# A change to a kernel

A Trainium2 kernel in raw Bass. Each change is traced through the code before it is run; then its result is given, and at the end why.

## The inputs

From the reference program:

~~~python
kernel_name = 'mk_xattn_ffn_d4_seqx_r8_5fcd25'
~~~

The reference program's inputs, by name, type and shape:

~~~text
x: float32 [8, 100, 128]
ctx_1024: float32 [8, 1444, 128]
mask_BxS2_bk0: bool [8, 1444]
mask_BxSxS2_if1: int32 [8, 100, 1444]
L0_xattn_Wq: float32 [128, 128]
L0_xattn_bq: float32 [128]
L0_xattn_Wkv: float32 [256, 128]
L0_xattn_bkv: float32 [256]
L0_xattn_gq: float32 [16, 8]
L0_xattn_gk: float32 [16, 8]
L0_xattn_Wo: float32 [128, 128]
L0_xattn_bo: float32 [128]
L0_ffn_gate_w: float32 [8, 128]
L0_ffn_w13_weight: float32 [8, 512, 128]
L0_ffn_w2_weight: float32 [8, 128, 256]
L1_xattn_Wq: float32 [128, 1024]
L1_xattn_Wk: float32 [128, 1024]
L1_xattn_Wv: float32 [128, 1024]
L1_xattn_Wo: float32 [1024, 128]
L1_ffn_Wq: float32 [128, 2560]
L1_ffn_Wkv: float32 [128, 5120]
L1_ffn_Ws: float32 [128, 40]
L1_ffn_Wd: float32 [128, 40]
L1_ffn_Wo: float32 [64, 640]
L2_xattn_Wq: float32 [128, 128]
L2_xattn_bq: float32 [128]
L2_xattn_Wk: float32 [128, 128]
L2_xattn_bk: float32 [128]
L2_xattn_Wv: float32 [128, 128]
L2_xattn_bv: float32 [128]
L2_xattn_Wo: float32 [128, 128]
L2_xattn_bo: float32 [128]
L2_ffn_gate_w: float32 [16, 128]
L2_ffn_w1: float32 [16, 128, 64]
L2_ffn_w3: float32 [16, 128, 64]
L2_ffn_w2: float32 [16, 64, 128]
L3_xattn_Wq: float32 [128, 128]
L3_xattn_bq: float32 [128]
L3_xattn_Wk: float32 [128, 128]
L3_xattn_bk: float32 [128]
L3_xattn_Wv: float32 [128, 128]
L3_xattn_bv: float32 [128]
L3_xattn_Wo: float32 [128, 128]
L3_xattn_bo: float32 [128]
L3_ffn_w_gate: float32 [128, 8]
L3_ffn_c_fc: float32 [8, 128, 384]
L3_ffn_c_proj: float32 [8, 192, 128]
~~~

## The kernel

This version passes the check below. Parts that the changes do not touch are left out, as marked.

~~~python
from contextlib import ExitStack
import concourse.bass as bass
from concourse import mybir
F32 = mybir.dt.float32
BF16 = mybir.dt.bfloat16
I32 = mybir.dt.int32
U8 = mybir.dt.uint8
ALU = mybir.AluOpType
ACT = mybir.ActivationFunctionType
AX = mybir.AxisListType.X
B = 8
T = 100
D = 128
S = 1444
H = 16
CT = 12
CW = 121
SP_ = CT * CW
NCH = 3
CH = SP_ // NCH
PAIRS = H // 2
DH = 8
GROUPS = 4
GH = H // GROUPS
GW = GH * T
VW = DH + 1
PARTS = 3
K_SEQ = (0, 1, 0, 2, 0, 1)
Q_SEQ = (0, 0, 1, 0, 2, 1)
STACK = 6 * 16
BIAS_ROW = STACK
SHIFT_ROW = STACK + 1
ROWS = STACK + 3
# ... lines 34 to 39 stand in the diff
    3: (8, 12, lambda half: half // 3),
}
CAPACITY = 512
SH, SE, SD, SK = 8, 5, 64, 3
SQ = SH * SE * SD
class Steps:
# ... lines 46 to 70 stand in the diff
        identb = sb("identb", [128, 128], BF16)
        headsum = sb("headsum", [128, 128])
        picks = sb("picks", [128, GH, VW])
        eps6 = sb("eps6", [128, 1])
        parity = sb("parity", [128, 2])
        before = sb("before", [128, 128])
# ... lines 77 to 90 left out
        for n in ("wq", "wk", "wv", "wo"):
            w[n, 1] = sb(f"{n}1", [128, 1024])
        gqk = sb("gqk", [128, 2, 128])
        swd = sb("swd", [128, 2 * SH * SE])
        swqv = sb("swqv", [128, SQ])
# ... lines 96 to 101 stand in the diff
        mv = sb("mv", [T, 2])
        rstd = sb("rstd", [T, 1])
        ctxT = sb("ctxT", [128, SP_])
        ctxN = sb("ctxN", [CW, CT, D])
        ctxTb = sb("ctxTb", [128, SP_], BF16)
        absent = sb("absent", [T, SP_], BF16)
        Kf = sb("Kf", [128, SP_])
        mask_in = Kf[0:T, :].bitcast(I32)
        Kp = sb("Kp", [128, PARTS, SP_], BF16)
        ktmp = Kp[:, :, :].rearrange("p a n -> p (a n)").bitcast(F32)[:, 0:SP_]
        KS = sb("KS", [128, PAIRS, SP_], BF16)
        QS = sb("QS", [128, PAIRS, 2 * T], BF16)
        V = sb("V", [CW, CT, 168])
        qn = sb("qn", [T, D])
# ... lines 116 to 118 left out
        mxp = sb("mxp", [T, H, NCH])
        MZ = sb("MZ", [T, PAIRS, 2, 3], BF16)
        rsum = sb("rsum", [T, H])
        attn = sb("attn", [T, D])
# ... lines 123 to 128 stand in the diff
        gsc = sb("gsc", [T, 16])
        small = sb("small", [T, 4])
# ... lines 131 to 133 left out
        ARENA = 6800
        arena = sb("arena", [128, ARENA])
        P = arena[:, 0:P_SLOTS * GW].rearrange("p (s n) -> p s n", s=P_SLOTS)
        qt = arena[:, 3200:4800]
        qtb = arena[:, 4800:5600].bitcast(BF16)
        accP = arena[:, 5600:6400].rearrange("p (s n) -> p s n", s=2)
# ... lines 140 to 147 stand in the diff
        prod = arena[0:T, 0:SQ]
        sq = arena[0:T, 2560:3072]
        sk = arena[0:T, 3072:3584]
        sv = arena[0:T, 3584:4096]
        sqT = arena[:, 4096:4496]
        skT = arena[:, 4496:4896]
        sc = arena[0:T, 4896:5696]
        pT = arena[0:T, 5696:6496]
        so = sq
        sz = arena[0:T, 3072:3392]
# ... lines 158 to 164 stand in the diff
        def once_now(name):
            return st.sem(name), st.count[name]
# ... lines 167 to 172 stand in the diff
            def load(n, l):
# ... lines 174 to 179 stand in the diff
                sp.dma_start(t[...], a[n]).then_inc(*did("weights_in1", by=16))
# ... lines 181 to 217 stand in the diff
                    sp.wait_ge(*seen(b, "q_out", l))
                    for s, part in enumerate(Q_SEQ):
# ... lines 220 to 246 stand in the diff
                    pool.tensor_tensor(ap, ap, half_power[0:T, 0:n], ALU.pow).then_inc(*did(*name))
                def norm(k):
                    pool.wait_ge(*seen(b, "ln_var", k))
                    power(("ln_rstd", k), rstd[:, :], 1)
                norm(0)
                pool.wait_ge(*seen(b, "q_ms"))
                power(("q_rms",), qss[:, :], H)
                norm(1)
                norm(2)
                for g in range(GROUPS):
                    for c in range(CT):
                        pool.wait_ge(*seen(b, "exp", 1, g, c))
                        t = g * CT + c
                        dst = accP[0:CW, g % 2, :]
                        if c == 0:
                            if g >= 2:
                                pool.wait_ge(*seen(b, "p_sums", g - 2))
                            pool.sem_inc(st.sem("pool_passed"), 1)
                            pool.tensor_copy(dst, P[0:CW, t % P_SLOTS, :]).then_inc(*did("p_added", g, c))
                        else:
# ... lines 267 to 302 stand in the diff
                    pe.wait_ge(*seen(b, "q_ready", l))
                    pe.transpose(bank[7][:, 0:T], qn[:, :], ident[0:T, 0:T]).then_inc(*did("qT_ps", l))
# ... lines 305 to 319 left out
                def max_scores(l, g, k):
                    i, ch = divmod(k, NCH)
# ... lines 322 to 326 left out
                    cols = slice(ch * CH, (ch + 1) * CH)
# ... lines 328 to 342 left out
                def scores(l, g, c):
                    t = g * CT + c
                    if c == 0:
                        pe.wait_ge(*seen(b, "shift", l, g))
                    if t >= 3:
                        pe.wait_ge(*seen(b, "exp", l, (t - 3) // CT, (t - 3) % CT))
                    bk = bank[t % 3]
                    cols = slice(c * CW, (c + 1) * CW)
# ... lines 351 to 360 left out
                    mm.then_inc(*did("scores", l, g, c))
# ... lines 362 to 382 left out
                def p_sums(g):
                    pe.wait_ge(*seen(b, "p_added", g, CT - 1))
                    pe.matmul(bank[6][:, 0:GW], ones[0:CW, :], accP[0:CW, g % 2, :], start=True, stop=True
                              ).then_inc(*did("p_sums", g))
                def heads_out(l, g):
                    if l == 1:
                        pe.wait_ge(*seen(b, "u_ready", g))
                        for i in range(GH):
                            h = GH * g + i
                            mm = pe.matmul(bank[7][64 * (h % 2):64 * (h % 2) + 64, (i // 2) * T:(i // 2 + 1) * T],
                                           w["wv", 1][:, h * 64:(h + 1) * 64], Un[:, i * T:(i + 1) * T],
# ... lines 394 to 399 left out
                        mm = pe.matmul(bank[6][0:T, h * VW:(h + 1) * VW], Osb[:, i * T:(i + 1) * T],
                                       picks[:, i, :], start=True, stop=True, skip_group_check=True)
# ... lines 402 to 431 stand in the diff
                            if l == 1 and g and u == 0:
# ... lines 433 to 440 left out
                    if l == 1:
                        p_sums(GROUPS - 1)
                        pe.wait_ge(*seen(b, "oT", GROUPS - 2))
                        heads_out(l, GROUPS - 1)
                    if l == 1:
                        pe.wait_ge(*seen(b, "oT", GROUPS - 1))
                        for p in range(8):
                            mm = pe.matmul(bank[6][0:T, 0:D], oT[:, p * T:(p + 1) * T],
# ... lines 449 to 454 stand in the diff
                    pe.matmul(bank[6][0:T, 0:D], attnT[:, :], w["wo", l][:, :], start=True, stop=True
                              ).then_inc(*did("y_ps", 2 * l))
# ... lines 457 to 462 stand in the diff
                        base = 3 * (ck % 2)
# ... lines 464 to 502 left out
                def switch():
# ... lines 504 to 507 left out
                    for which in range(3):
# ... lines 509 to 512 left out
                        src = swk if which == 1 else swqv
# ... lines 514 to 552 left out
                    for c in range(3):
                        n = 128 if c < 2 else 64
                        mm = pe.matmul(bank[7][0:T, 0:D], szT[0:n, c * T:(c + 1) * T], swo[0:n, c, :],
                                       start=(c == 0), stop=(c == 2))
                    mm.then_inc(*did("y_ps", 3))
                for l in range(4):
# ... lines 559 to 561 left out
                    else:
# ... lines 563 to 601 stand in the diff
                        act.activation(QS[STACK:ROWS, 2 * g:2 * g + 2, :].rearrange("p a n -> p (a n)"),
                                       b7b[STACK:ROWS, 0:GW], ACT.Copy).then_inc(*did("shift", l, g))
                        for c in range(CT):
                            t = g * CT + c
                            act.wait_ge(*seen(b, "scores", l, g, c))
                            if t >= P_SLOTS:
                                o = t - P_SLOTS
                                u = (o % CT) if l == 1 else 4 * ((o % CT) // 4) + 3
                                act.wait_ge(*seen(b, "values", l, o // CT, u))
                                if l == 1:
                                    act.wait_ge(*seen(b, "p_added", o // CT, o % CT))
                            act.activation(P[0:CW, t % P_SLOTS, :], bank[t % 3][0:CW, 0:GW], ACT.Exp
# ... lines 614 to 619 stand in the diff
                                act.wait_ge(*seen(b, "heads", l, g - 1))
# ... lines 621 to 626 stand in the diff
                                   ).then_inc(*did("oT", g))
                def q_path(l):
                    act.wait_ge(*seen(b, "qT_ps", l))
                    act.activation(qTf[:, :], bank[7][:, 0:T], ACT.Copy, scale=float(DH) ** -0.5
                                   ).then_inc(*did("qT", l))
                def q_wide():
                    for n in range(2):
                        act.wait_ge(*seen(b, "qh_ps", n))
                        act.activation(qTh[:, n * 400:(n + 1) * 400], bank[n][:, 0:400], ACT.Copy, scale=0.125
# ... lines 636 to 643 left out
                    act.activation(qtb[:, :], qt[:, :], ACT.Copy).then_inc(*did("qt"))
                def experts(l):
                    e, ni, _ = MOE[l]
                    act.wait_ge(*seen(b, "top", l))
                    act.activation(ex[:, 0:e], lg[:, 0:e], ACT.Exp, bias=small[:, 0:1]).then_inc(*did("route_exp", l))
# ... lines 649 to 654 left out
                def switch():
                    act.wait_ge(*seen(b, "gates_z"))
                    act.activation(ex[:, 0:80], lg[:, 0:80], ACT.Exp, scale=-1.0).then_inc(*did("gates_exp"))
                    for which, dst, bk in ((0, sqT, 5), (1, skT, 6)):
                        act.wait_ge(*seen(b, "switch_T_ps", which))
                        act.activation(dst, bank[bk][:, 0:400], ACT.Copy).then_inc(*did("switch_T", which))
                    act.wait_ge(*seen(b, "self_shifted", 1))
                    act.activation(sc, sc, ACT.Exp, scale=float(SD) ** -0.5).then_inc(*did("self_exp"))
                    for n in (0, 1):
                        act.wait_ge(*seen(b, "self_pT_ps", n))
                        act.activation(pT[:, n * 400:(n + 1) * 400], bank[2 + n][0:T, 0:400], ACT.Copy
                                       ).then_inc(*did("self_pT", n))
                    act.wait_ge(*seen(b, "switch_zT_ps"))
                    act.activation(szT[:, 0:2 * T], bank[5][:, 0:2 * T], ACT.Copy).then_inc(*did("switch_zT"))
                    act.activation(szT[0:64, 2 * T:3 * T], bank[5][0:64, 2 * T:3 * T], ACT.Copy
# ... lines 670 to 676 stand in the diff
                    exps(l)
# ... lines 678 to 680 left out
                        experts(l)
# ... lines 682 to 687 stand in the diff
            V_.memset(eps6[:, :], 1e-6).then_inc(*did("setup_bf16"))
# ... lines 689 to 701 stand in the diff
                    link(V_.bn_aggr(mv[:, :], bn[:, :]))
                    V_.tensor_scalar(rstd[:, :], mv[:, 1:2], 1e-5, None, ALU.add).then_inc(*did("ln_var", k))
                    dve.wait_ge(*seen(b, "ln_rstd", k))
                    V_.tensor_scalar(xn[:, :], x[:, :], mv[:, 0:1], rstd[:, 0:1], ALU.subtract, ALU.mult
                                     ).then_inc(*did("xn", k))
                    dve.wait_ge(*seen(b, "xnT_ps", k))
                    V_.tensor_copy(xnT[:, :], bank[7][:, 0:T]).then_inc(*did("xnT", k))
                def add_y(k, ps, bias=None):
                    dve.wait_ge(*seen(b, "y_ps", k))
                    if bias is not None:
                        link(V_.tensor_tensor(yb[:, :], ps, bias, ALU.add))
                        V_.tensor_tensor(x[:, :], x[:, :], yb[:, :], ALU.add).then_inc(*did("x_out", k))
# ... lines 714 to 734 stand in the diff
                        link(V_.tensor_tensor(qn[:, :], bank[6][0:T, 0:D], w["bq", l][0:T, :], ALU.add))
                        link(V_.tensor_tensor(q2[:, :], qn[:, :], qn[:, :], ALU.mult))
                        link(V_.reduce_sum(qss[:, :], q2[:, :].rearrange("p (h d) -> p h d", h=H), AX))
                        V_.tensor_scalar(qss[:, :], qss[:, :], 1.0 / DH, 1e-6, ALU.mult, ALU.add).then_inc(*did("q_ms"))
                        dve.wait_ge(*seen(b, "q_rms"))
                        link(V_.tensor_tensor(q2[:, :].rearrange("p (h d) -> p h d", h=H),
                                              qn[:, :].rearrange("p (h d) -> p h d", h=H),
                                              qss[:, :].unsqueeze(2).to_broadcast([T, H, DH]), ALU.mult))
                        V_.tensor_tensor(qn[:, :], q2[:, :], gqk[0:T, 0, :], ALU.mult).then_inc(*did("q_ready", l))
                    else:
                        V_.tensor_tensor(qn[:, :], bank[6][0:T, 0:D], w["bq", l][0:T, :], ALU.add
                                         ).then_inc(*did("q_ready", l))
                    dve.wait_ge(*seen(b, "qT", l))
                    for e in (0, 1):
                        link(V_.tensor_scalar(qm[:, e * T:(e + 1) * T], qTf[:, :], parity[:, e:e + 1], None, ALU.mult))
                    link(V_.tensor_copy(Qp[:, 0, :], qm[:, :]))
                    link(V_.tensor_tensor(qm[:, :], qm[:, :], Qp[:, 0, :], ALU.subtract))
                    link(V_.tensor_copy(Qp[:, 1, :], qm[:, :]))
                    V_.tensor_tensor(Qp[:, 2, :], qm[:, :], Qp[:, 1, :], ALU.subtract).then_inc(*did("q_parts", l))
                def maxima(l, g):
                    for k in range(12):
                        i, ch = divmod(k, NCH)
                        n = g * 12 + k
                        dve.wait_ge(*seen(b, "max_scores", l, n))
                        V_.reduce_max(mxp[:, GH * g + i, ch:ch + 1], bank[3 + n % 2][0:T, 0:CH], AX
# ... lines 760 to 765 stand in the diff
                        V_.tensor_reduce(flat[:, 6 * p + 1:6 * p + 6:4],
                                         mxp[:, 2 * p:2 * p + 2, :], AX, ALU.max, negate=True
                                         ).then_inc(*did("maxima", l, g))
                def sums_out(g):
# ... lines 770 to 772 left out
                    link(V_.reciprocal(Un, bank[6][:, 0:GW]))
                    dve.wait_ge(*seen(b, "values", 1, g, CT - 1))
                    V_.tensor_tensor(Un, bank[5][:, 0:GW], Un, ALU.mult).then_inc(*did("u_ready", g))
# ... lines 776 to 790 left out
                def experts(l):
# ... lines 792 to 808 left out
                    if l == 3:
                        dve.sem_inc(*did("kept"))
# ... lines 811 to 813 left out
                        V_.tensor_tensor(comb[:, 0:e], ex[:, 0:e], rank[:, 0:e], ALU.mult).then_inc(*did("comb", l))
# ... lines 815 to 819 left out
                    for ck in range(ni // 4):
# ... lines 821 to 825 left out
                        link(V_.scalar_tensor_tensor(h_, th[ck % 2], 1.0, bank[base + 1][:, 0:GW], ALU.add, ALU.mult))
                        link(V_.tensor_tensor(h_, h_, bank[base][:, 0:GW], ALU.mult))
# ... lines 828 to 834 stand in the diff
                    dve.wait_ge(*seen(b, "gates_ps"))
# ... lines 836 to 839 left out
                    link(V_.tensor_scalar(ex[:, 0:80], ex[:, 0:80], 1.0, None, ALU.add))
                    link(V_.reciprocal(ex[:, 0:80], ex[:, 0:80]))
                    link(V_.tensor_tensor(comb[:, 0:80], ex[:, 0:80], msk[:, 0:80], ALU.mult))
                    n = 0
                    for which, dst in ((0, sq), (1, sk), (2, sv)):
                        off = 40 if which == 0 else 0
                        for k in range(5):
                            dve.wait_ge(*seen(b, "switch_ps", n))
                            V_.tensor_tensor(prod[:, k * 512:(k + 1) * 512].rearrange("t (a d) -> t a d", a=8),
                                             bank[n % 5][0:T, :].rearrange("t (a d) -> t a d", a=8),
                                             comb[:, off + 8 * k:off + 8 * k + 8].unsqueeze(2).to_broadcast([T, 8, SD]),
                                             ALU.mult).then_inc(*did("gated", n))
# ... lines 852 to 869 left out
                    link(V_.tensor_tensor(so.rearrange("t (h d) -> t h d", h=SH),
                                          bank[4][0:T, :].rearrange("t (h d) -> t h d", h=SH),
                                          rsum[:, 0:8].unsqueeze(2).to_broadcast([T, SH, SD]), ALU.mult))
                    for h in range(SH):
                        ins = V_.tensor_tensor(prod[:, h * 320:(h + 1) * 320].rearrange("t (e d) -> t e d", e=SE),
                                               so[:, h * SD:(h + 1) * SD].unsqueeze(1).to_broadcast([T, SE, SD]),
                                               msk[:, 40 + 5 * h:45 + 5 * h].unsqueeze(2).to_broadcast([T, SE, SD]),
                                               ALU.mult)
                    link(ins)
# ... lines 879 to 898 stand in the diff
                            maxima(l, g + 1)
                    if l == 1:
# ... lines 901 to 939 stand in the diff
    for k in range(GH):
# ... lines 941 to 943 left out
    a["parity"] = np.stack([(p // DH) % 2 == 0, (p // DH) % 2 == 1], 1).astype(f)
    a["before"] = (p[:, None] < p[None, :]).astype(f)
    q = np.arange(16)
    a["earlier"] = r(np.broadcast_to((q[None, :] < q[:, None]).astype(f)[None], (128, 16, 16)))
    pad = np.zeros((1, SP_), f)
# ... lines 949 to 957 left out
    for l, wq, bq, wk, bk, wv, bv, wo in (
        (0, i["L0_xattn_Wq"].T, i["L0_xattn_bq"], i["L0_xattn_Wkv"][:128].T, i["L0_xattn_bkv"][:128],
         i["L0_xattn_Wkv"][128:].T, i["L0_xattn_bkv"][128:], i["L0_xattn_Wo"].T),
        (2, i["L2_xattn_Wq"], i["L2_xattn_bq"], i["L2_xattn_Wk"], i["L2_xattn_bk"],
         i["L2_xattn_Wv"], i["L2_xattn_bv"], i["L2_xattn_Wo"]),
        (3, i["L3_xattn_Wq"].T, i["L3_xattn_bq"], i["L3_xattn_Wk"].T, i["L3_xattn_bk"],
# ... lines 964 to 999 left out
def kernel(**inputs):
# ... lines 1001 to 1006 left out
    known = None
    for _ in range(2):
# ... lines 1009 to 1011 left out
        a["scratch_k"] = nc.dram_tensor("scratch_k", (128, PARTS, SP_), BF16, kind="Internal").ap()
        a["scratch_q"] = nc.dram_tensor("scratch_q", (128, PARTS, 2 * T), BF16, kind="Internal").ap()
        a["out"] = nc.dram_tensor("out_x", (B, T, D), F32, kind="ExternalOutput").ap()
        known = build(nc, a, known)
    r = run_bass_kernel_spmd(nc, [{f"in_{n}": v for n, v in arrays.items()}], core_ids=[0])
    return r.results[0]["out_x"]
~~~

## The check

Each version is built for the chip and then run in the instruction-level simulator with its race detector on. The run must end, and the outputs must be finite and agree with the reference within bounds. A version can fail by a data race, a semaphore race, a deadlock, NaN or inf, wrong values, a read of memory that it has not written, or a refusal by the build. The simulator fills memory that was never written with NaN and refuses most reads of bytes that still belong to an earlier tile.

## Change 1, to the kernel above

~~~diff
--- before.py
+++ after.py
@@ -34,6 +34,8 @@
 NEG = -float(2 ** 30)
 P_SLOTS = 8
 SMALL = (0, 2, 3)
+NEXT_SMALL = {0: 2, 2: 3, 3: 0}
+V_BANKS = (3, 4, 0, 1)
 MOE = {
     0: (8, 16, lambda half: half // 4),
     2: (16, 8, lambda half: half),
@@ -46,25 +48,43 @@
     def __init__(self, nc, ctx, known):
         self.nc, self.ctx, self.known = nc, ctx, known
         self.sems, self.count, self.mark = {}, {}, {}
+        self.before_loop, self.others, self.first = {}, set(), {}
     def sem(self, name):
         if name not in self.sems:
             self.sems[name] = self.ctx.enter_context(self.nc.semaphore(name))
         return self.sems[name]
+    def engine(self):
+        self.others = set(self.count)
+    def loop(self):
+        for name, n in self.count.items():
+            if name not in self.others:
+                self.before_loop[name] = n
+        self.first.update({k: v for k, v in self.mark.items() if k[0] not in self.others})
+    def result(self):
+        return ({n: c - self.before_loop.get(n, 0) for n, c in self.count.items()},
+                dict(self.mark), dict(self.first))
     def did(self, name, *key, by=1):
         self.count[name] = self.count.get(name, 0) + by
         self.mark[(name,) + key] = self.count[name]
         return self.sem(name), by
     def seen(self, turn, name, *key):
-        totals, marks = self.known if self.known else ({}, {})
+        if turn is None:
+            return self.once(name, *key)
         if not self.known:
             return self.sem(name), turn * 2 + 1
-        return self.sem(name), turn * totals[name] + marks[(name,) + key]
+        return self.sem(name), turn * self.known[0][name] + self.known[1][(name,) + key]
+    def ahead(self, turn, name, *key):
+        if not self.known:
+            return self.sem(name), turn * 2 + 1
+        totals, marks, first = self.known
+        assert marks[(name,) + key] == first[(name,) + key] + totals[name]
+        return self.sem(name), turn * totals[name] + first[(name,) + key]
     def once(self, name, *key):
-        return self.sem(name), self.known[1][(name,) + key] if self.known else 1
+        return self.sem(name), self.known[2][(name,) + key] if self.known else 1
 def build(nc, a, known):
     with ExitStack() as ctx:
         st = Steps(nc, ctx, known)
-        did, seen, once = st.did, st.seen, st.once
+        did, seen, ahead, once = st.did, st.seen, st.ahead, st.once
         def sb(name, shape, dt=F32):
             return ctx.enter_context(nc.sbuf_tensor(name, shape, dt))
         ident = sb("ident", [128, 128])
@@ -96,6 +116,7 @@
         swk = sb("swk", [128, SQ])
         swo = sb("swo", [128, 3, 128])
         x = sb("x", [T, D])
+        x_next = sb("x_next", [T, D])
         xn = sb("xn", [T, D])
         xnT = sb("xnT", [128, T])
         bn = sb("bn", [T, 6])
@@ -123,6 +144,7 @@
         q2 = attn
         attnT = sb("attnT", [128, T])
         yb = sb("yb", [T, D])
+        x_last = yb
         acnt = sb("acnt", [T, 8])
         lg = sb("lg", [T, 80])
         ex = sb("ex", [T, 80])
@@ -140,8 +162,8 @@
         Osb = arena[:, 6400:6800]
         qm = arena[:, 6400:6400 + 2 * T]
         cmp = arena[0:T, 5696:6496].rearrange("t (a n) -> t a n", a=2)
-        mrow_in = arena[0:1, 0:SP_ // 4].bitcast(U8)
-        mrow = arena[0:1, 400:400 + SP_ // 2].bitcast(BF16)
+        mrow_in = arena[0:1, 3200:3200 + SP_ // 4]
+        mrow = arena[0:1, 3600:3600 + SP_ // 2].bitcast(BF16)
         qTh = Kf[:, 0:800]
         oT = Kf[:, 0:800]
         Un = Osb
@@ -158,7 +180,6 @@
         szT = arena[:, 6496:6796]
         th = [arena[:, 400 * i:400 * i + 400] for i in (0, 1)]
         hm = [arena[:, 400 * i:400 * i + 400] for i in (2, 3)]
-        combT = None
         bank = [ctx.enter_context(nc.psum_tensor(f"bank{i}", [128, 512], F32)) for i in range(8)]
         b7b = bank[7][:, :].bitcast(BF16)
         scratch_k, scratch_q = a["scratch_k"], a["scratch_q"]
@@ -167,6 +188,11 @@
         block = ctx.enter_context(nc.Block())
         @block.sync
         def _(sp):
+            st.engine()
+            for t, n in ((ctxT[:, :], "ctxT"),):
+                sp.dma_start(t, a[n][0]).then_inc(*did(f"{n}_in", by=16))
+            sp.dma_start(mrow_in.bitcast(I32), a["mrow"][0]).then_inc(*did("mrow_in", by=16))
+            sp.dma_start(x_next[:, :], a["x"][0]).then_inc(*did("x_in", by=16))
             for t, n in ((ident, "ident"), (headsum, "headsum"), (picks, "picks"), (parity, "parity"),
                          (before, "before"), (earlier, "earlier"), (gqk, "gqk")):
                 sp.dma_start(t[...], a[n]).then_inc(*did("const_in", by=16))
@@ -174,6 +200,28 @@
                 sp.dma_start(w[n, l][...], a[f"{n}{l}"]).then_inc(*did(f"weights_in{l}", by=16))
             for n in ("wq", "wk", "wv", "wo", "bq", "bk", "bv", "bo", "gw", "wa", "wb", "w2"):
                 load(n, 0)
+            b = None
+            def inputs(src):
+                sp.dma_start(ctxT[:, :], src("ctxT")).then_inc(*did("ctxT_in", by=16))
+                sp.dma_start(mrow_in.bitcast(I32), src("mrow")).then_inc(*did("mrow_in", by=16))
+                sp.dma_start(x_next[:, :], src("x")).then_inc(*did("x_in", by=16))
+            def k_stack(l, prev):
+                sp.wait_ge(*seen(b, "k_parts", l))
+                sp.dma_start(scratch_k, Kp[:, :, :]).then_inc(*did("k_out", l, by=16))
+                if prev is not None:
+                    sp.wait_ge(*seen(b, "scores", "end", prev))
+                    sp.sem_inc(st.sem("sync_passed"), 1)
+                if l == 0:
+                    sp.wait_ge(*seen(b, "mrow_ready"))
+                    sp.dma_start(KS[BIAS_ROW:BIAS_ROW + 1, :, :],
+                                 mrow[:, :].unsqueeze(1).to_broadcast([1, PAIRS, SP_])
+                                 ).then_inc(*did(f"k_stacked{l}", by=16))
+                sp.wait_ge(*seen(b, "k_out", l))
+                for s, part in enumerate(K_SEQ):
+                    sp.dma_start(KS[16 * s:16 * s + 16, :, :],
+                                 scratch_k[:, part, :].rearrange("(p r) n -> r p n", r=16)
+                                 ).then_inc(*did(f"k_stacked{l}", by=16))
+            k_stack(0, None)
             for n in ("wq", "wk", "wv", "wo"):
                 load(n, 1)
             for t, n in ((swd, "swd"), (swk, "swk"), (swo, "swo")):
@@ -181,37 +229,13 @@
             for l in (2, 3):
                 for n in ("wq", "wk", "wv", "wo", "bq", "bk", "bv", "bo", "gw", "wa", "wb", "w2"):
                     load(n, l)
+            st.loop()
             with sp.Fori(0, B) as b:
                 sp.wait_ge(st.sem("turn_open"), b + 1)
                 sp.sem_inc(st.sem("sync_passed"), 1)
-                sp.dma_start(x[:, :], a["x"][b]).then_inc(*did("x_in", by=16))
-                sp.dma_start(ctxT[:, :], a["ctxT"][b]).then_inc(*did("ctxT_in", by=16))
-                sp.dma_start(arena[0:1, 0:SP_ // 4].bitcast(I32), a["mrow"][b]).then_inc(*did("mrow_in", by=16))
+                sp.dma_start(mask_in, a["mask"][b]).then_inc(*did("mask_in", by=16))
                 sp.dma_start(ctxN[:, :, :], a["ctxN"][b]).then_inc(*did("ctxN_in", by=16))
-                sp.dma_start(mask_in, a["mask"][b]).then_inc(*did("mask_in", by=16))
                 sp.dma_start(swqv[:, :], a["swq"]).then_inc(*did("swqv_in", "q", by=16))
-                def k_stack(l):
-                    sp.wait_ge(*seen(b, "k_parts", l))
-                    sp.dma_start(scratch_k, Kp[:, :, :]).then_inc(*did("k_out", l, by=16))
-                    if l == 0:
-                        sp.wait_ge(*seen(b, "mrow_ready"))
-                    else:
-                        sp.wait_ge(*seen(b, "scores", "end", l - 1))
-                        sp.sem_inc(st.sem("sync_passed"), 1)
-                    if l == 0:
-                        sp.dma_start(KS[BIAS_ROW:BIAS_ROW + 1, :, :],
-                                     mrow[:, :].unsqueeze(1).to_broadcast([1, PAIRS, SP_])
-                                     ).then_inc(*did("k_stacked", l, by=16))
-                    sp.wait_ge(*seen(b, "k_out", l))
-                    for s, part in enumerate(K_SEQ):
-                        sp.dma_start(KS[16 * s:16 * s + 16, :, :],
-                                     scratch_k[:, part, :].rearrange("(p r) n -> r p n", r=16)
-                                     ).then_inc(*did("k_stacked", l, by=16))
-                def bias_row(l):
-                    sp.wait_ge(*seen(b, "scores", "end", l - 1))
-                    sp.dma_start(KS[BIAS_ROW:BIAS_ROW + 1, :, :],
-                                 a["padrow"].unsqueeze(1).to_broadcast([1, PAIRS, SP_])
-                                 ).then_inc(*did("k_stacked", l, by=16))
                 def q_stack(l):
                     sp.wait_ge(*seen(b, "q_parts", l))
                     sp.dma_start(scratch_q, Qp[:, :, :]).then_inc(*did("q_out", l, by=16))
@@ -220,27 +244,41 @@
                         sp.dma_start(QS[16 * s:16 * s + 16, :, :],
                                      scratch_q[:, part, :].rearrange("(p r) n -> r p n", r=16)
                                      ).then_inc(*did("q_stacked", l, by=16))
-                k_stack(0)
                 q_stack(0)
-                bias_row(1)
+                sp.wait_ge(*seen(b, "scores", "end", 0))
+                sp.dma_start(KS[BIAS_ROW:BIAS_ROW + 1, :, :],
+                             a["padrow"].unsqueeze(1).to_broadcast([1, PAIRS, SP_])
+                             ).then_inc(*did("bias_row_in", by=16))
+                k_stack(2, 0)
                 sp.wait_ge(*seen(b, "switch_ps", 4))
                 sp.dma_start(swqv[:, :], a["swv"]).then_inc(*did("swqv_in", "v", by=16))
-                for l in (2, 3):
-                    k_stack(l)
-                    q_stack(l)
+                q_stack(2)
+                k_stack(3, 2)
+                sp.wait_ge(*seen(b, "v_ps", 3, 3))
+                inputs(lambda n: a[n][1:][b])
+                q_stack(3)
+                k_stack(0, 3)
                 sp.wait_ge(*seen(b, "x_out", 7))
                 sp.sem_inc(st.sem("sync_passed"), 1)
-                sp.dma_start(a["out"][b], x[:, :]).then_inc(*did("out_stored", by=16))
+                sp.dma_start(a["out"][b], x_last[:, :]).then_inc(*did("out_stored", by=16))
                 sp.wait_ge(*seen(b, "out_stored"))
-                sp.sem_inc(st.sem("turn_open"), 1)
+            sp.wait_ge(*ahead(B, "k_stacked0"))
         @block.gpsimd
         def _(pool):
+            st.engine()
             for n, (ap, value) in enumerate((
                     (ones[:, :], 1.0), (half_power[:, :], -0.5), (KS[STACK:ROWS, :, :], 1.0),
                     (QS[STACK:ROWS, :, :], 1.0), (MZ[:, :, :, :], 0.0), (V[:, :, :], 0.0),
                     (acnt[:, :], 0.0), (MZ[:, :, :, 0:1], 1.0))):
                 pool.memset(ap, value).then_inc(*did("pool_setup"))
                 pool.wait_ge(*once_now("pool_setup"))
+            b = None
+            def context_bf16():
+                pool.wait_ge(*seen(b, "ctxT_in"))
+                pool.sem_inc(st.sem("pool_passed"), 1)
+                pool.tensor_copy(ctxTb[:, :], ctxT[:, :]).then_inc(*did("ctxTb"))
+            context_bf16()
+            st.loop()
             with pool.Fori(0, B) as b:
                 pool.wait_ge(st.sem("turn_open"), b + 1)
                 def power(name, ap, n):
@@ -267,36 +305,44 @@
                             pool.wait_ge(*seen(b, "p_added", g, c - 1))
                             pool.tensor_tensor(dst, dst, P[0:CW, t % P_SLOTS, :], ALU.add).then_inc(*did("p_added", g, c))
                 for k in range(3, 8):
+                    if k == 7:
+                        context_bf16()
                     norm(k)
         @block.tensor
         def _(pe):
+            st.engine()
             pe.wait_ge(*once("pool_setup"))
             pe.wait_ge(*once("const_in"))
             pe.wait_ge(*once("setup_bf16"))
+            b = None
+            def k_chunk(l, ch):
+                if ch:
+                    pe.wait_ge(*seen(b, "k_chunk_read", l, ch - 1))
+                pe.matmul(bank[7][:, 0:CH], w["wk", l][:, :], ctxT[:, ch * CH:(ch + 1) * CH],
+                          start=True, stop=True).then_inc(*did("k_ps", l, ch))
+            def k_squares(ch):
+                pe.wait_ge(*seen(b, "k_squared", ch))
+                pe.matmul(bank[7][:, 0:CH], headsum[:, :], ktmp[:, ch * CH:(ch + 1) * CH],
+                          start=True, stop=True).then_inc(*did("k_ss", ch))
+            def v_proj(l):
+                for c in range(CT):
+                    mm = pe.matmul(bank[V_BANKS[c // 3]][0:CW, (c % 3) * 144:(c % 3) * 144 + 144],
+                                   ctxT[:, c * CW:(c + 1) * CW], w["wv", l][:, :], start=True, stop=True)
+                    if c % 3 == 2:
+                        mm.then_inc(*did("v_ps", l, c // 3))
+            pe.wait_ge(*once("weights_in0"))
+            pe.wait_ge(*once("ctxT_in"))
+            for ch in range(NCH):
+                k_chunk(0, ch)
+                k_squares(ch)
+            v_proj(0)
+            st.loop()
             with pe.Fori(0, B) as b:
                 pe.wait_ge(st.sem("turn_open"), b + 1)
                 def norm_T(k):
                     pe.wait_ge(*seen(b, "xn", k))
                     pe.transpose(bank[7][:, 0:T], xn[:, :], ident[0:T, 0:T]).then_inc(*did("xnT_ps", k))
                     pe.wait_ge(*seen(b, "xnT", k))
-                def prep(l):
-                    if l == 0:
-                        pe.wait_ge(*seen(b, "ctxT_in"))
-                    else:
-                        pe.wait_ge(*seen(b, "x_out", 2 * l - 1))
-                    for ch in range(NCH):
-                        pe.matmul(bank[ch][:, 0:CH], w["wk", l][:, :], ctxT[:, ch * CH:(ch + 1) * CH],
-                                  start=True, stop=True).then_inc(*did("k_ps", l, ch))
-                    for c in range(CT):
-                        mm = pe.matmul(bank[3 + c // 3][0:CW, (c % 3) * 144:(c % 3) * 144 + 144],
-                                       ctxT[:, c * CW:(c + 1) * CW], w["wv", l][:, :], start=True, stop=True)
-                        if c % 3 == 2:
-                            mm.then_inc(*did("v_ps", l, c // 3))
-                    if l == 0:
-                        for ch in range(NCH):
-                            pe.wait_ge(*seen(b, "k_squared", ch))
-                            pe.matmul(bank[ch][:, 0:CH], headsum[:, :], ktmp[:, ch * CH:(ch + 1) * CH],
-                                      start=True, stop=True).then_inc(*did("k_ss", ch))
                 def q_small(l):
                     pe.matmul(bank[6][0:T, 0:D], xnT[:, :], w["wq", l][:, :], start=True, stop=True
                               ).then_inc(*did("q_ps", l))
@@ -402,30 +448,40 @@
                     mm.then_inc(*did("heads", l, g))
                 def cross(l):
                     pe.wait_ge(*once(f"weights_in{l}"))
-                    if l != 1:
-                        prep(l)
+                    nl = NEXT_SMALL.get(l)
+                    if nl is not None:
+                        pe.wait_ge(*once(f"weights_in{nl}"))
                     norm_T(2 * l)
                     if l == 1:
                         q_wide()
                         pe.wait_ge(*seen(b, "qt"))
-                        pe.wait_ge(*seen(b, "ctxTb"))
+                        pe.wait_ge(*ahead(b, "ctxTb"))
                         pe.wait_ge(*seen(b, "ctxN_in"))
-                        pe.wait_ge(*seen(b, "k_stacked", 1))
+                        pe.wait_ge(*seen(b, "bias_row_in"))
                     else:
                         q_small(l)
-                        pe.wait_ge(*seen(b, "k_stacked", l))
+                        of = ahead if l == 0 else seen
+                        pe.wait_ge(*of(b, f"k_stacked{l}"))
                         pe.wait_ge(*seen(b, "q_stacked", l))
-                        pe.wait_ge(*seen(b, "v_ready", l, 3))
+                        pe.wait_ge(*of(b, "v_ready", l, 3))
                     if l == 3:
                         pe.wait_ge(*seen(b, "absent"))
+                        pe.wait_ge(*seen(b, "ctxT_in"))
                     for k in range(12):
                         max_scores(l, 0, k)
                     for g in range(GROUPS):
                         if l == 1 and g > 1:
                             pe.wait_ge(*seen(b, "oT", g - 2))
+                        if l != 1 and g:
+                            pe.wait_ge(*seen(b, "k_chunk_read", nl, g - 1))
                         shift_T(l, g)
                         for u in range(3):
                             for c in range(4 * u, 4 * u + 4):
+                                if l != 1 and g < NCH and c == 4:
+                                    pe.wait_ge(*seen(b, "shift", l, g))
+                                    k_chunk(nl, g)
+                                if l == 3 and g < NCH and c == 9:
+                                    k_squares(g)
                                 scores(l, g, c)
                                 if g + 1 < GROUPS:
                                     max_scores(l, g + 1, c)
@@ -449,6 +505,7 @@
                                            w["wo", 1][:, p * 128:(p + 1) * 128], start=(p == 0), stop=(p == 7))
                         mm.then_inc(*did("y_ps", 2 * l))
                         return
+                    v_proj(nl)
                     pe.wait_ge(*seen(b, "attn", l))
                     pe.transpose(bank[7][:, 0:T], attn[:, :], ident[0:T, 0:T]).then_inc(*did("attnT_ps", l))
                     pe.wait_ge(*seen(b, "attnT", l))
@@ -457,6 +514,7 @@
                 def experts(l):
                     e, ni, of_half = MOE[l]
                     norm_T(2 * l + 1)
+                    pe.wait_ge(*seen(b, "v_ready", NEXT_SMALL[l], 3))
                     pe.matmul(bank[6][0:T, 0:e], xnT[:, :], w["gw", l][:, :], start=True, stop=True
                               ).then_inc(*did("logits", l))
                     def up(ck):
@@ -563,39 +621,20 @@
                         experts(l)
         @block.scalar
         def _(act):
+            st.engine()
             act.wait_ge(*once("pool_setup"))
             act.wait_ge(*once("setup_bf16"))
+            b = None
+            def k_rms():
+                act.wait_ge(*seen(b, "k_chunk_read", 0, NCH - 1))
+                act.activation(ktmp[:, :], ktmp[:, :], ACT.Ln, bias=eps6[:, 0:1], scale=1.0 / DH
+                               ).then_inc(*did("k_log"))
+                act.wait_ge(*seen(b, "k_log"))
+                act.activation(ktmp[:, :], ktmp[:, :], ACT.Exp, scale=-0.5).then_inc(*did("k_rms"))
+            k_rms()
+            st.loop()
             with act.Fori(0, B) as b:
                 act.wait_ge(st.sem("turn_open"), b + 1)
-                def prep(l):
-                    act.wait_ge(*once(f"weights_in{l}"))
-                    if l == 0:
-                        act.wait_ge(*seen(b, "absent"))
-                        act.wait_ge(*seen(b, "ctxT_in"))
-                        act.activation(ctxTb[:, :], ctxT[:, :], ACT.Copy).then_inc(*did("ctxTb"))
-                    for ch in range(NCH):
-                        act.wait_ge(*seen(b, "k_ps", l, ch))
-                        cols = slice(ch * CH, (ch + 1) * CH)
-                        act.activation(Kf[:, cols], bank[ch][:, 0:CH], ACT.Identity, bias=w["bk", l][:, 0:1]
-                                       ).then_inc(*did("k_biased", l, ch))
-                    if l == 0:
-                        for ch in range(NCH):
-                            cols = slice(ch * CH, (ch + 1) * CH)
-                            act.wait_ge(*seen(b, "k_biased", l, ch))
-                            act.activation(ktmp[:, cols], Kf[:, cols], ACT.Square).then_inc(*did("k_squared", ch))
-                        for ch in range(NCH):
-                            cols = slice(ch * CH, (ch + 1) * CH)
-                            act.wait_ge(*seen(b, "k_ss", ch))
-                            act.activation(ktmp[:, cols], bank[ch][:, 0:CH], ACT.Ln, bias=eps6[:, 0:1], scale=1.0 / DH
-                                           ).then_inc(*did("k_log", ch))
-                        act.wait_ge(*seen(b, "k_log", NCH - 1))
-                        act.activation(ktmp[:, :], ktmp[:, :], ACT.Exp, scale=-0.5).then_inc(*did("k_rms"))
-                        act.wait_ge(*seen(b, "k_normed"))
-                    else:
-                        act.wait_ge(*seen(b, "k_biased", l, NCH - 1))
-                    act.activation(Kp[:, 0, :], Kf[:, :], ACT.Copy).then_inc(*did("k_high", l))
-                    act.wait_ge(*seen(b, "k_rest", l))
-                    act.activation(Kp[:, 1, :], Kf[:, :], ACT.Copy).then_inc(*did("k_middle", l))
                 def exps(l):
                     for g in range(GROUPS):
                         act.wait_ge(*seen(b, "shift_ps", l, g))
@@ -614,6 +653,8 @@
                                            ).then_inc(*did("exp", l, g, c))
                             if l == 1 and c == 10 and g > 0:
                                 heads_T(g - 1)
+                            if l == 3 and g == GROUPS - 1 and c == 3:
+                                k_rms()
                         if l != 1:
                             act.wait_ge(*seen(b, "values", l, g, CT - 1))
                             if g > 0:
@@ -621,6 +662,9 @@
                             act.activation(Osb, bank[5][:, 0:GW], ACT.Copy).then_inc(*did("o_copied", l, g))
                     if l == 1:
                         heads_T(GROUPS - 1)
+                        return
+                    act.wait_ge(*seen(b, "attnT_ps", l))
+                    act.activation(attnT[:, :], bank[7][:, 0:T], ACT.Copy).then_inc(*did("attnT", l))
                 def heads_T(g):
                     act.wait_ge(*seen(b, "heads", 1, g))
                     act.activation(oT[:, 2 * g * T:(2 * g + 2) * T], bank[7][:, 0:2 * T], ACT.Copy
@@ -670,7 +714,6 @@
                                    ).then_inc(*did("switch_zT"))
                 for l in range(4):
                     if l != 1:
-                        prep(l)
                         q_path(l)
                     else:
                         q_wide()
@@ -682,6 +725,7 @@
         @block.vector
         def _(dve):
             V_ = nc.vector
+            st.engine()
             dve.wait_ge(*once("pool_setup"))
             dve.wait_ge(*once("const_in"))
             V_.tensor_copy(identb[:, :], ident[:, :]).then_inc(*did("setup_bf16"))
@@ -689,13 +733,56 @@
             V_.tensor_scalar(neg_eye[0:T, :, :], ident[0:T, 0:T].unsqueeze(1).to_broadcast([T, GH, T]), NEG, None, ALU.mult
                              ).then_inc(*did("setup_bf16"))
             V_.tensor_tensor(gqk[:, 0, :], gqk[:, 0, :], gqk[:, 1, :], ALU.mult).then_inc(*did("setup_bf16"))
+            b = None
+            def link(ins):
+                s, n = did("vector_order", st.count.get("vector_order", 0))
+                ins.then_inc(s, n)
+                dve.wait_ge(*seen(b, "vector_order", st.count["vector_order"] - 1))
+            def k_bias(l, ch):
+                cols = slice(ch * CH, (ch + 1) * CH)
+                dve.wait_ge(*seen(b, "k_ps", l, ch))
+                if l == 0:
+                    link(V_.tensor_scalar(Kf[:, cols], bank[7][:, 0:CH], w["bk", l][:, 0:1], None, ALU.add))
+                    V_.tensor_tensor(ktmp[:, cols], Kf[:, cols], Kf[:, cols], ALU.mult).then_inc(*did("k_squared", ch))
+                else:
+                    V_.tensor_scalar(Kf[:, cols], bank[7][:, 0:CH], w["bk", l][:, 0:1], None, ALU.add
+                                     ).then_inc(*did("k_chunk_read", l, ch))
+            def k_square_sums(ch):
+                dve.wait_ge(*seen(b, "k_ss", ch))
+                V_.tensor_copy(ktmp[:, ch * CH:(ch + 1) * CH], bank[7][:, 0:CH]).then_inc(*did("k_chunk_read", 0, ch))
+            def k_split(l):
+                if l == 0:
+                    dve.wait_ge(*seen(b, "k_rms"))
+                    link(V_.tensor_tensor(Kf[:, :], Kf[:, :], ktmp, ALU.mult))
+                else:
+                    dve.wait_ge(*seen(b, "k_chunk_read", l, NCH - 1))
+                link(V_.tensor_copy(Kp[:, 0, :], Kf[:, :]))
+                link(V_.tensor_tensor(Kf[:, :], Kf[:, :], Kp[:, 0, :], ALU.subtract))
+                link(V_.tensor_copy(Kp[:, 1, :], Kf[:, :]))
+                V_.tensor_tensor(Kp[:, 2, :], Kf[:, :], Kp[:, 1, :], ALU.subtract).then_inc(*did("k_parts", l))
+            def v_bias(l):
+                for u in range(4):
+                    dve.wait_ge(*seen(b, "v_ps", l, u))
+                    V_.tensor_tensor(V[:, 3 * u:3 * u + 3, 0:144],
+                                     bank[V_BANKS[u]][0:CW, 0:432].rearrange("p (a n) -> p a n", a=3),
+                                     w["bv", l][0:CW, :].unsqueeze(1).to_broadcast([CW, 3, 144]), ALU.add
+                                     ).then_inc(*did("v_ready", l, u))
+            def mask_row():
+                dve.wait_ge(*seen(b, "mrow_in"))
+                V_.tensor_scalar(mrow[:, :], mrow_in.bitcast(U8), 0.0, NEG, ALU.is_equal, ALU.mult
+                                 ).then_inc(*did("mrow_ready"))
+            mask_row()
+            dve.wait_ge(*once("weights_in0"))
+            for ch in range(NCH):
+                k_bias(0, ch)
+                k_square_sums(ch)
+            k_split(0)
+            v_bias(0)
             dve.sem_inc(st.sem("turn_open"), 1)
+            st.loop()
             with dve.Fori(0, B) as b:
-                dve.wait_ge(st.sem("turn_open"), b + 1)
-                def link(ins):
-                    s, n = did("vector_order", st.count.get("vector_order", 0))
-                    ins.then_inc(s, n)
-                    dve.wait_ge(*seen(b, "vector_order", st.count["vector_order"] - 1))
+                dve.wait_ge(*ahead(b, "x_in"))
+                link(V_.tensor_copy(x[:, :], x_next[:, :]))
                 def norm(k):
                     link(V_.bn_stats(bn[:, :], x[:, :]))
                     dve.sem_inc(st.sem("vector_passed"), 1)
@@ -714,21 +801,6 @@
                     else:
                         V_.tensor_tensor(x[:, :], x[:, :], ps, ALU.add).then_inc(*did("x_out", k))
                     dve.wait_ge(*seen(b, "x_out", k))
-                def prep(l):
-                    if l == 0:
-                        dve.wait_ge(*seen(b, "k_rms"))
-                        V_.tensor_tensor(Kf[:, :], Kf[:, :], ktmp, ALU.mult).then_inc(*did("k_normed"))
-                    dve.wait_ge(*seen(b, "k_high", l))
-                    V_.tensor_tensor(Kf[:, :], Kf[:, :], Kp[:, 0, :], ALU.subtract).then_inc(*did("k_rest", l))
-                    dve.wait_ge(*seen(b, "k_middle", l))
-                    V_.tensor_tensor(Kp[:, 2, :], Kf[:, :], Kp[:, 1, :], ALU.subtract).then_inc(*did("k_parts", l))
-                def v_bias(l):
-                    for u in range(4):
-                        dve.wait_ge(*seen(b, "v_ps", l, u))
-                        V_.tensor_tensor(V[:, 3 * u:3 * u + 3, 0:144],
-                                         bank[3 + u][0:CW, 0:432].rearrange("p (a n) -> p a n", a=3),
-                                         w["bv", l][0:CW, :].unsqueeze(1).to_broadcast([CW, 3, 144]), ALU.add
-                                         ).then_inc(*did("v_ready", l, u))
                 def q_path(l):
                     dve.wait_ge(*seen(b, "q_ps", l))
                     if l == 0:
@@ -760,6 +832,10 @@
                                       ).then_inc(*did("max_chunk", l, n))
                         if l == 1 and g >= 2 and k == 3:
                             sums_out(g - 2)
+                        if l != 1 and g and k == 5:
+                            k_bias(NEXT_SMALL[l], g - 1)
+                        if l == 3 and g and k == 10:
+                            k_square_sums(g - 1)
                     dve.wait_ge(*seen(b, "max_chunk", l, g * 12 + 11))
                     flat = MZ[:, :, :, :].rearrange("t p e k -> t (p e k)")
                     for p in (2 * g, 2 * g + 1):
@@ -828,7 +904,8 @@
                         dve.wait_ge(*seen(b, "weighed", l, ck))
                         V_.tensor_tensor(h_, h_, bank[base + 2][:, 0:GW], ALU.mult).then_inc(*did("hidden", l, ck))
                     dve.wait_ge(*seen(b, "down", l, ni // 4 - 1))
-                    V_.tensor_tensor(x[:, :], x[:, :], bank[7][0:T, 0:D], ALU.add).then_inc(*did("x_out", 2 * l + 1))
+                    V_.tensor_tensor((x_last if l == 3 else x)[:, :], x[:, :], bank[7][0:T, 0:D], ALU.add
+                                     ).then_inc(*did("x_out", 2 * l + 1))
                     dve.wait_ge(*seen(b, "x_out", 2 * l + 1))
                 def switch():
                     norm(3)
@@ -879,20 +956,15 @@
                     V_.reduce_sum(sz, prod.rearrange("t (h n) -> t n h", h=SH), AX).then_inc(*did("switch_z"))
                     add_y(3, bank[7][0:T, 0:D])
                 for l in range(4):
+                    norm(2 * l)
+                    if l != 1:
+                        q_path(l)
                     if l == 0:
                         dve.wait_ge(*seen(b, "mask_in"))
                         V_.tensor_scalar(absent[:, :], mask_in, 0.0, None, ALU.is_equal).then_inc(*did("absent"))
-                        dve.wait_ge(*seen(b, "mrow_in"))
-                        V_.tensor_scalar(mrow[:, :], mrow_in[:, :], 0.0, NEG, ALU.is_equal, ALU.mult
-                                         ).then_inc(*did("mrow_ready"))
-                        dve.wait_ge(*seen(b, "x_in"))
-                    if l != 1:
-                        dve.wait_ge(*once(f"weights_in{l}"))
-                        prep(l)
-                        v_bias(l)
-                    norm(2 * l)
-                    if l != 1:
-                        q_path(l)
+                        dve.wait_ge(*seen(b, "absent"))
+                    if l == 3:
+                        mask_row()
                     maxima(l, 0)
                     for g in range(GROUPS):
                         if g + 1 < GROUPS:
@@ -901,39 +973,39 @@
                         sums_out(GROUPS - 2)
                         sums_out(GROUPS - 1)
                     if l != 1:
+                        k_split(NEXT_SMALL[l])
                         dve.wait_ge(*seen(b, "heads", l, GROUPS - 1))
                         o3 = bank[6][0:T, 0:H * VW].rearrange("t (h d) -> t h d", h=H)
                         link(V_.reciprocal(rsum[:, :], o3[:, :, DH:VW].rearrange("t h d -> t (h d)")))
                         V_.tensor_tensor(attn[:, :].rearrange("t (h d) -> t h d", h=H), o3[:, :, 0:DH],
                                          rsum[:, :].unsqueeze(2).to_broadcast([T, H, DH]), ALU.mult
                                          ).then_inc(*did("attn", l))
-                        dve.wait_ge(*seen(b, "attnT_ps", l))
-                        V_.tensor_copy(attnT[:, :], bank[7][:, 0:T]).then_inc(*did("attnT", l))
+                        v_bias(NEXT_SMALL[l])
                         add_y(2 * l, bank[6][0:T, 0:D], w["bo", l][0:T, :])
                         experts(l)
                     else:
                         add_y(2, bank[6][0:T, 0:D])
                         switch()
-        return st.count, st.mark
+                dve.sem_inc(st.sem("turn_open"), 1)
+        return st.result()
 def layout(i):
     import numpy as np
     f = np.float32
     r = lambda v: np.ascontiguousarray(v)
     wide = lambda v: r(np.broadcast_to(np.asarray(v)[None, :], (128, v.shape[0])))
+    once_more = lambda v: r(np.concatenate([v, v[-1:]], 0))
     rows = np.minimum(np.arange(SP_), S - 1)
     ctx = np.asarray(i["ctx_1024"])[:, rows]
     a = {
-        "x": r(i["x"]),
-        "ctxT": r(ctx.transpose(0, 2, 1)),
+        "x": once_more(i["x"]),
+        "ctxT": once_more(ctx.transpose(0, 2, 1)),
         "ctxN": r(ctx.reshape(B, CT, CW, D).transpose(0, 2, 1, 3)),
         "mask": r(np.asarray(i["mask_BxSxS2_if1"])[:, :, rows]),
         "ident": np.eye(128, dtype=f),
-        "ones_": None,
     }
-    del a["ones_"]
     m = np.zeros((B, 1, SP_), np.uint8)
     m[:, 0, :S] = np.asarray(i["mask_BxS2_bk0"]).view(np.uint8)
-    a["mrow"] = m.view(np.int32)
+    a["mrow"] = once_more(m.view(np.int32))
     p = np.arange(128)
     a["headsum"] = (p[:, None] // DH == p[None, :] // DH).astype(f)
     picks = np.zeros((128, GH, VW), f)
~~~

### Trace

1. Hunks in order.
- Constants `NEXT_SMALL`, `V_BANKS`; `Steps` gains `engine`, `loop`, `result`, `ahead`, and `once` now reads first marks.
- New `x_next`; `x_last = yb`; `mrow_in` moves to arena 3200, `mrow` to 3600; `combT` goes.
- Sync: prologue loads, `k_stack(0, None)`, prefetch `inputs`, semaphores `k_stacked{l}` and `bias_row_in`.
- Pool: `context_bf16` in the prologue and at k == 7.
- Tensor: `k_chunk` and `k_squares` on bank 7 inside the groups, `v_proj` on banks 3, 4, 0, 1 at the end of a small layer.
- Scalar: `prep` goes, `k_rms` and the `attnT` copy come.
- Vector: `k_bias`, `k_split`, `v_bias`, `mask_row`, and `turn_open`.
- Layout: one extra row for `x`, `ctxT`, `mrow`.

2. Counts. Do the first-mark and turn formulas agree? `v_ready`: prologue 1..4, loop l=0 makes (2,u) 5..8, l=2 makes (3,u) 9..12, l=3 makes (0,u) 13..16. The total is 16-4=12, so `ahead(b, "v_ready", 0, 3)` is 12b+4, and the assert gives 16 == 4+12. `k_stacked0`: 7 DMAs of 16 is 112, loop mark 224, total 112; turn 0 waits 112. `x_in`, `ctxT_in`: first 16, mark 32, total 16. `k_chunk_read`: prologue 1..3, loop 4..12, total 9; `seen(b, ..., 0, 2)` is 9b+12. `vector_order` is keyed by its count, and `before_loop` is subtracted. The closures see `b = None` in the prologue and the loop variable afterwards. All agree.

3. Prologue order. Can it stall? Sync issues context, row, x, constants and layer 0 weights before `k_stack(0, None)`. Vector needs `pool_setup`, `const_in`, `mrow_in`, `weights_in0`, all already issued. PE needs those and `ctxT_in`. Per chunk: `k_ps` → Kf, `k_squared` → `k_ss` → `k_chunk_read`, and the next `k_chunk` waits for it. Scalar then makes `k_rms`, Vector makes `k_parts`. Weights 1 to 3 follow. No cycle. The row DMA into `KS[BIAS_ROW]` follows `mrow_ready`, which follows Vector's wait for the memsets.

4. Bank 7, middle trip l=0, g=1. PE waits `k_chunk_read(2, 0)`, runs `shift_T`; at c=4 it waits `shift(0,1)`, so Scalar has finished reading, then `k_chunk(2,1)` writes 484 fp32 columns, 1936 bytes of one bank. Vector reads it in `maxima(0,2)` at k=5. Its max_scores k=5 is issued at PE's c=5, after `k_chunk`, so no cycle. At g=3 PE waits `k_chunk_read(2,2)` before `shift_T`.

5. Layer 3. `k_squares(g)` at c=9 waits `k_squared(g)`, made by Vector after k=5, which needs only max_scores 5. Vector's `k_square_sums` at k=10 needs `k_ss`, issued before max_scores 10. PE then meets `k_chunk_read(0, g)` before the next shift. Scalar's `k_rms` at g=3, c=3 needs `k_chunk_read(0,2)`, already required by PE's shift for g=3. Vector's `k_split(0)` follows all maxima, so PE and Scalar can reach that point. The order closes.

6. Are banks 3, 4, 0, 1 free at `v_proj(nl)`? Every max chunk was read before the last `maxima`, which the last shift needs. Whether PE has waited for the last exps before `v_proj` rests on the value matmuls, whose lines are left out; they consume P, so they must follow the exps. Readers are `v_bias`; PE next touches those banks in `experts`, after the added `v_ready` wait, or, for the projection in the prologue, in the first turn's layer 0 after `ahead(b, "v_ready", 0, 3)`. In between come only banks 6 and 7.

7. V itself. `v_bias(nl)` rewrites V after Vector waited `heads(l, 3)`, hence after layer l's values. Layer 1 takes `ctxN`, for which PE waits `ctxN_in`, so V for layer 2 can sit through it.

8. ctxT. `inputs` overwrites it after `v_ps(3,3)`, issued at the end of cross(2). All three `k_chunk(3, ch)` and the projection precede that on PE, and the Trainium skill says matmuls complete in program order. Pool's read for the previous prefetch gave `ctxTb`, which layer 1 awaited. In layer 3 PE waits `ctxT_in` at 16b+32 before using the next context. The last turn reads row 8 of 9, which `once_more` supplies.

9. Kf and Kp. The mask DMA enters Kf at the start of a turn; sync has already waited `k_parts(0)`, the last Kf reader. Vector waits `mask_in` and `absent` before `k_bias(2,0)` in maxima(0,1). `qTh` and `oT` in layer 1 follow `k_split(2)` through the x_out and norm chain; PE's `oT` reads precede `y_ps` 2, so `k_bias(3,0)` is later. `ktmp` overlays Kp: in layer 3 its first write follows PE's wait for `k_stacked3`, which sync issues after `k_out`. `k_split(0)` links the multiply before it writes `Kp[:, 0, :]` over `ktmp`.

10. KS. `k_stack(2, 0)` waits the end of layer 0 scores only and writes rows 0 to 95 during layer 1. Does layer 1 read those rows? Its operand lines are left out; it waits only `bias_row_in` for KS, beside its wait for `ctxTb`, and no layer 1 stack was ever loaded into rows 0 to 95. The bias row, 96, is disjoint. `k_stack(0, 3)` replaces the bias row after layer 3's scores, and the next layer 0 awaits all seven DMAs.

11. Arena. `mrow_in` takes 3200..3563 and `mrow` 3600..4326. P ends at 3200; th and hm end at 1600; cmp starts at 5696; Osb and qm start at 6400. Overlaps are qt, sk, sv, sz, sqT, all layer 1. The load follows layer 2's `v_ps`, and the row is read out before the next layer 0 starts scoring.

12. Outputs. `x_last` is `yb`; the next write of `yb` is `add_y(0)`. Vector waits `mask_in` of that turn earlier, and sync issues that only after `out_stored`. `x_next` is copied with a linked wait; its next load follows `v_ps(3,3)`. The last prefetched x is never read.

13. Removed waits. Vector and Scalar lose `weights_in{l}`. Vector reads `bk` for layer nl after `k_ps`, behind PE's added `weights_in{nl}` wait; `bq`, `bv`, `bo` follow q_ps, v_ps, y_ps similarly. Scalar no longer reads weight biases. Vector no longer waits `turn_open`, being its only incrementer. Can it run a turn too far? Turn b+1 needs `mask_in` from sync, past sync's own wait, and Pool's and Scalar's results each turn.

14. Operands. `tensor_scalar` takes a PSUM input and a [128,1] scalar; `V_.tensor_tensor` in `v_bias` has one PSUM input; Pool copies SBUF only. `Kf * Kf` starts both inputs at partition 0. Same-engine reads after writes are linked or wait on a semaphore such as `k_chunk_read`, `k_rms` or `k_log`. `attnT` on Scalar waits `attnT_ps`, and PE waits `attnT` before bank 7 is reused. SBUF grows by 512 bytes per partition for `x_next`.

15. Weighing. No fault was met in the printed lines. The riskiest new access is the bank 7 sharing between shifts and key chunks, closed by `pe.wait_ge(*seen(b, "shift", l, g))` and the `k_chunk_read` wait before `shift_T`. What remains are the left-out layer 1 operands on KS and the value waits before `v_proj`. The forecast is a pass.

Verdict before the run: it passes the check (chance of passing: 73 in 100).

### Result

The version failed with a semaphore race.

~~~text
SemaphoreRace: The program ends on core 0 but no engine of the core is ordered after these semaphore increments. Wait for each on core 0 before the program ends (a plain Pool drain also waits for Pool's own DMAs):
  semaphore $102 x_in: SP (I-229) (incremented it to 144)
~~~

## Trying a fix

The message says that the program ends with no engine ordered after the SP increment that takes `x_in` to 144. The prologue load makes 16, and `inputs(lambda n: a[n][1:][b])` adds 16 in each of 8 turns: 144. The only wait is Vector's `dve.wait_ge(*ahead(b, "x_in"))`, for 16b+16, and it reaches 128 in the last turn. The prefetch set off the fault: its last load serves a turn that does not exist. Step 12 saw that this x is never read, but not that its DMA still needs a wait. The same slip was sought in the sister loads: PE and Pool wait for the last `ctxT_in`, `mask_row` for the last `mrow_in`, and Sync for the last `k_stacked0`. A repair must wait for 144 after the loop, beside the `k_stacked0` wait on the engine that issued the load.

~~~diff
--- before.py
+++ after.py
@@ -264,4 +264,5 @@
                 sp.wait_ge(*seen(b, "out_stored"))
             sp.wait_ge(*ahead(B, "k_stacked0"))
+            sp.wait_ge(*ahead(B, "x_in"))
         @block.gpsimd
         def _(pool):
~~~

`ahead(B, "x_in")` gives 8 * 16 + 16 = 144, and its assertion holds as 32 == 16 + 16. All nine loads are issued before Sync reaches the wait, and none waits for anything after it, so no deadlock can arise. No memory is added. The message lists only this semaphore, so the end of the program should now be clean. What remains is a fault that the first stop hid, such as wrong values or a stricter check of the outputs. Chance of passing: 93 in 100.

The patched version passed the check.

The run confirms that waiting for `ahead(B, "x_in")` after Sync's loop cures the fault; the patched version was not run on a chip. No wait inside the loop is added, so the prefetch keeps its place in the loop, and the unused ninth load stays. The cause says a repair "must wait for 144 after the loop, beside the `k_stacked0` wait"; the message asks for any engine, so Vector could wait after its own loop instead.

## Why change 1 failed

The rule, that this DMA's increment must be ordered before the program's end, comes from the message. Before the change each turn loaded its own `x`, and Vector's `dve.wait_ge(*seen(b, "x_in"))` in that turn covered it, the last included.

On a chip the values in `out_x` do not depend on this load. The Trainium skill's DMA page makes only the full increment proof of landing, and no engine here waited for the last one; what follows on a chip is not settled here.

The trace in hindsight. Step 12 is where it fell short: "The last prefetched x is never read." The sentence is true, but the step took an unread buffer as harmless and did not ask who waits for that DMA's semaphore. Step 2 had the first mark and the total per turn, but stopped at the formula and did not carry it to the end of the last turn. The printed line `sp.wait_ge(*ahead(B, "k_stacked0"))` shows that one leftover prefetch was already drained after the loop, so each DMA in `inputs` needed the same question. Step 8 likewise noted the ninth row and stopped at its bounds.

Step 3's "already issued" overstates matters, since `pool_setup` is counted by Pool's memsets and not issued by Sync, but no stall follows. Step 15's "No fault was met in the printed lines" shows what the trace missed, since the loads of `x_next` and the wait on `x_in` are all printed. Its remaining doubts, the KS operands and value waits, were not the reported fault.

To carry over. When a loop is changed to prefetch the next turn's inputs, compare each prefetch semaphore's final count with the largest value any engine waits for, the last unused prefetch included. A load whose data is never read still needs a wait, or for Pool's own DMAs a plain Pool drain, that orders its increment before the end.
